# A change to a kernel

A Trainium2 kernel in raw Bass. Each change is traced through the code before it is run; then its result is given, and at the end why.

## The inputs

From the reference program:

~~~python
kernel_name = 'mk_vit_tower_d2_tok_img1024_r4_8d6f5a'
~~~

The reference program's inputs, by name, type and shape:

~~~text
x: float32 [32, 96, 96, 3]
L0_tok_W_proj: float32 [256, 768]
L0_tok_b_proj: float32 [256]
L0_tok_pos_emb: float32 [36, 256]
L0_attn_Wq: float32 [256, 256]
L0_attn_bq: float32 [256]
L0_attn_Wk: float32 [256, 256]
L0_attn_bk: float32 [256]
L0_attn_Wv: float32 [256, 256]
L0_attn_bv: float32 [256]
L0_attn_Wo: float32 [256, 256]
L0_attn_bo: float32 [256]
L0_ffn_base_w: float32 [256, 256]
L0_ffn_base_b: float32 [256]
L0_ffn_lora_A: float32 [256, 8]
L0_ffn_lora_B: float32 [8, 8, 256]
L0_ffn_router_w: float32 [8, 256]
L0_ffn_router_b: float32 [8]
L1_attn_Qw: float32 [256, 256]
L1_attn_Kw: float32 [256, 256]
L1_attn_Vw: float32 [256, 256]
L1_ffn_W_r: float32 [256, 256]
L1_ffn_W_k: float32 [256, 256]
L1_ffn_W_v: float32 [256, 256]
L1_ffn_mu_r: float32 [256]
L1_ffn_mu_k: float32 [256]
~~~

## The kernel

This version passes the check below. Parts that the changes do not touch are left out, as marked.

~~~python
from contextlib import ExitStack
import concourse.bass as bass
from concourse import mybir
F32 = mybir.dt.float32
BF16 = mybir.dt.bfloat16
F32R = mybir.dt.float32r
ALU = mybir.AluOpType
ACT = mybir.ActivationFunctionType
AX = mybir.AxisListType.X
P = 128
B, HW, C = 32, 96, 3
PATCH = 16
GRID = HW // PATCH
NTOK = GRID * GRID
PD = PATCH * PATCH * C
KC = PD // P
E = 256
KT = E // P
NH, DH = 16, 16
HPT = P // DH
NE, R = 8, 8
LORA_SCALING = 16.0 / R
LN_EPS = 1e-5
DEN_EPS = 1e-6
STEP_IMGS = 8
STEPS = B // STEP_IMGS
STOK = STEP_IMGS * NTOK
IMGS = [3, 3, 2]
U = len(IMGS)
T = [n * NTOK for n in IMGS]
OFF = [0, T[0], T[0] + T[1]]
TMAX = max(T)
NEG = -1e30
FB = 5
PE_BODY = """
    B_tr1.0 F_k0 F_k1 F_q0 B_tr1.1 F_q1 B_tr1.2 B_ffn0 B_ffn1 B_ffn2 P_tok0 B_z0 B_z1 F_v0 B_lora0
    B_lora1 F_v1 P_tok1 B_z2 F_v2 B_lora2 B_tr2.0 F_sc0 B_tr2.1 B_atv0 B_tr2.2 B_atv1 B_sc0 B_atv2
    B_sc1 B_pt0 B_sc2 F_sc1 B_pv0 B_pt1 B_pt2 P_tok2 B_pv1 B_pv2 F_den0 F_den1 F_sc2 B_tr3.0 P_tr0.0
    F_sc3 B_tr3.1 F_av0 F_sc4 B_tr3.2 B_rk0 B_rk1 B_rk2 B_out0 B_out1 F_wo0 F_sc5 F_av1 B_out2
    P_tr0.1 F_wo1 F_av2 P_tr0.2 F_wo2
"""
ACT_BODY = """
    B_ct1.0 B_ct1.1 P_x0 B_ct1.2 F_k0 F_k1 B_ffn0 P_x1 B_ffn1 F_q0 B_z0 B_ffn2 B_z1 F_q1 F_spr0 P_x2
    B_z2 B_ap2.0 B_ap2.1 B_ct2.0 B_ct2.1 B_ap2.2 B_atv0 B_ct2.2 F_spr1 B_atv1 B_sc0 B_atv2 B_pt0
    B_sc1 B_sc2 B_pt1 B_pt2 B_ap3.0 P_ap0.0 B_ct3.0 B_ap3.1 B_ct3.1 B_ap3.2 B_ct3.2 P_ct0.0 B_rk0
    B_rk1 P_ap0.1 B_rk2 F_ap1.0 P_ct0.1 P_ap0.2 P_ct0.2 F_ap1.1 F_ap1.2
"""
DVE_BODY = """
    B_ffn0 B_h2a0 B_lmax0 F_k0 B_lsub0 B_ffn1 B_lmax1 B_lsub1 B_lrec0 B_ffn2 B_gate0 B_lmax2 B_lrec1
    B_h2a1 B_gate1 B_z0 B_z1 B_lsub2 F_k1 F_q0 B_lrec2 P_tok0 B_h2a2 B_gate2 P_st0.0 B_lora0 B_z2
    B_st2.0 B_lora1 B_mv2.0 B_ve2.0 F_v0 B_st2.1 F_cum0 B_mv2.1 B_ve2.1 F_v1 B_lora2 B_st2.2 B_mv2.2
    B_ve2.2 F_q1 P_tok1 F_sc0 B_sc0 F_cum1 P_mv0.0 B_smax0 B_nmax0 P_st0.1 B_sc1 B_prec0 P_mv0.1
    B_smax1 B_nmax1 B_sc2 B_smax2 F_v2 B_nmax2 F_sc1 B_prec1 B_pv0 P_ve0.0 B_st3.0 B_mv3.0 B_prec2
# ... lines 54 to 58 left out
POOL_BODY = """
# ... lines 60 to 63 left out
def vit_tower_kernel(nc, a):
    out = a["out"].rearrange("b n e -> (b n) e")
    ctx = ExitStack()
    with ctx:
        def sb(name, shape, dt=F32):
            return ctx.enter_context(nc.sbuf_tensor(name, shape, dt))
        def sem(name):
            return ctx.enter_context(nc.semaphore(name))
        bank = [ctx.enter_context(nc.psum_tensor(f"bank{k}", [P, 512], F32)) for k in range(8)]
        names = ["L0_attn_Wk", "L0_attn_Wv", "L0_attn_Wq", "L0_attn_Wo",
                 "L1_attn_Qw", "L1_attn_Kw", "L1_attn_Vw", "L1_ffn_W_r", "L1_ffn_W_k", "L1_ffn_W_v"]
        wp_hi, wp_lo = sb("wp_hi", [P, KC, E], F32R), sb("wp_lo", [P, KC, E], F32R)
        WP_HALVES = [slice(0, KC // 2), slice(KC // 2, KC)]
        SPLIT = names[:3]
        w_hi = {n: sb(n + "_hi", [P, KT, E], F32R) for n in SPLIT}
        w_lo = {n: sb(n + "_lo", [P, KT, E], F32R) for n in SPLIT}
        wT = {n: sb(n + "_T", [P, KT, E]) for n in names[3:]}
        NCAT = E + NE + R
        wcat = sb("wcat", [P, KT, NCAT])
        G = sb("G", [P, KT, E])
        loraB = sb("loraB", [P, E])
        ident = sb("ident", [P, P])
        pos = sb("pos", [TMAX, E])
        bproj = sb("bproj", [TMAX, E])
        bv = sb("bv", [TMAX, E])
        bo = sb("bo", [TMAX, E])
        baseb = sb("baseb", [TMAX, E])
        routb = sb("routb", [TMAX, NE])
        bq = sb("bq", [P, KT])
        bk = sb("bk", [P, KT])
        bq1 = sb("bq1", [P, KT])
        bk1 = sb("bk1", [P, KT])
        nbq = sb("nbq", [P, KT])
        nbk = sb("nbk", [P, KT])
        mur = sb("mur", [P, KT])
        muk = sb("muk", [P, KT])
        mask01 = sb("mask01", [TMAX, TMAX])
        maskadd = sb("maskadd", [TMAX, TMAX])
        headmask = sb("headmask", [P, HPT])
        blockones = sb("blockones", [P, P])
        restart = sb("restart", [P, STOK])
        mhalf = sb("mhalf", [TMAX, 1])
        xT = sb("xT", [P, KC, STOK])
        x_hi, x_lo = sb("x_hi", [P, KC, STOK], F32R), sb("x_lo", [P, KC, STOK], F32R)
        xn0_hi, xn0_lo = sb("xn0_hi", [P, KT, STOK], F32R), sb("xn0_lo", [P, KT, STOK], F32R)
        hF = sb("hF", [TMAX, U, E])
        hbo = sb("hbo", [TMAX, U, E])
        kT = sb("kT", [P, KT, STOK])
        qT = sb("qT", [P, KT, STOK])
        qexp = sb("qexp", [P, KT, HPT, STOK])
        vpad = sb("vpad", [TMAX, U, NH // 2, 2, 2, DH])
        kcum = sb("kcum", [P, KT, STOK])
        kmin = kcum
        qk = sb("qk", [P, KT, STOK])
        qmin = qk
        rden = sb("rden", [P, KT, STOK])
        S = sb("S", [P, U, NH, TMAX])
        staged = S[:, :, :, :].rearrange("p u h t -> p (u h t)")
        wp_raw = staged[:, 0:KC * E].rearrange("p (c e) -> p c e", c=KC)
        w_raw = {n: staged[:, (KC + KT * j) * E:(KC + KT * (j + 1)) * E].rearrange("p (k e) -> p k e", k=KT)
                 for j, n in enumerate(SPLIT)}
        attnT = sb("attnT", [P, U, KT, TMAX])
        hB = sb("hB", [TMAX, U, E])
        hbb = sb("hbb", [TMAX, U, E])
        logit = sb("logit", [TMAX, U, NE])
        lmax = sb("lmax", [TMAX, U])
        lsub = sb("lsub", [TMAX, U, NE])
        lexp = sb("lexp", [TMAX, U, NE])
        lsum = sb("lsum", [TMAX, U])
        lrec = sb("lrec", [TMAX, U])
        gate = sb("gate", [TMAX, U, NE], BF16)
        mid = sb("mid", [TMAX, U, R])
        z = sb("z", [TMAX, U, P])
        zT = sb("zT", [P, U, TMAX])
        at = sb("at", [P, U, KT, TMAX])
        v1 = sb("v1", [TMAX, U, E])
        sm = sb("sm", [TMAX, U, TMAX])
        smax = sb("smax", [TMAX, U])
        nmax = sb("nmax", [TMAX, U])
        prob = sb("prob", [TMAX, U, TMAX])
        psm = sb("psm", [TMAX, U])
        prec = sb("prec", [TMAX, U])
# ... lines 146 to 154 left out
        xn_back = sb("xn_back", [TMAX, U, E])
        xnT_back = sb("xnT_back", [P, KT, STOK])
        class LN:
            def __init__(self, n):
# ... lines 159 to 163 left out
                self.rs = sb(f"ln{n}_rs", [TMAX, U])
                self.xn = xn_back if n else sb("xn_front", [TMAX, U, E])
                self.xnT = xnT_back if n else None
                self.stats_done = sem(f"ln{n}_stats_done")
                self.var_done = sem(f"ln{n}_var_done")
# ... lines 169 to 174 left out
        s = {n: sem(n) for n in [
            "wp_hi_ready", "wp_lo_ready", "w_hi_ready", "w_lo_ready", "cat_loaded", "lora_loaded", "pos_loaded", "bproj_loaded", "rows_loaded", "vecs_loaded",
            "const_step", "ident_ready", "masks_ready", "zeros_ready", "pos_ready", "bias1_ready",
            "g_mm", "g_ready", "wv_halved",
            "x_hi_ready", "x_lo_ready", "xn0_lo_ready", "tok_mm", "hF_ready", "k_mm", "k_min", "k_exp", "kT_ready",
            "q_mm", "q_min", "q_exp", "qT_ready", "v_mm", "vpad_ready", "qexp_ready", "qexp_pool", "kcum_ready",
            "qk_ready", "den_mm", "den_floor", "rden_ready", "s_mm", "s_masked", "av_mm", "attnT_ready",
            "wo_mm", "hbo_ready", "h1_ready",
            "ffn_mm", "logit_ready", "lmax_ready", "lsub_ready", "lexp_ready", "lrec_ready", "gate_ready",
# ... lines 184 to 192 left out
        TOK_BANK, K_BANK, Q_BANK, V_BANK, S_BANK, AV_BANK, WO_BANK = 0, [1, 2], [3, 4], [1, 2, 3], [1, 2], 3, 4
        DEN_BANK = [4, 3]
        def tr(n, u):
            b = TOK_BANK if n == 0 else FB + u
            return bank[b][:, 0:KT * T[u]].rearrange("p (k t) -> p k t", k=KT)
        block = ctx.enter_context(nc.Block())
        AHEAD = {"P": 1, "F": 0, "B": -1}
        def run(eng, steps, body, first={}):
            body = body.split()
            def turn(i, kinds):
                for name in body:
                    if name[0] in kinds:
                        j = i + AHEAD[name[0]]
                        if isinstance(j, int) and j == 0 and name in first:
                            first[name]()
                        steps[name[:-1].rstrip(".")](j, int(name[-1]))
# ... lines 209 to 215 left out
        def _(sp):
            def load_x(i, u):
                sp.dma_start(xT[:, :, OFF[u]:OFF[u] + T[u]],
                             a["x"][bass.ds(i * P, P), :, OFF[u]:OFF[u] + T[u]]).then_inc(x_loaded[u], 16)
            def load_w(n, dst, signal):
                sp.dma_start(dst, a[n].rearrange("(t p) n -> p t n", p=P)).then_inc(signal, 16)
            def row(dst, n, signal="rows_loaded"):
                v = a[n].rearrange("(o n) -> o n", o=1)
                sp.dma_start(dst, v.to_broadcast([TMAX, v.shape[1]])).then_inc(s[signal], 16)
            for j, h in enumerate(WP_HALVES):
                sp.dma_start(wp_raw[:, h, :], a["L0_tok_W_proj"].rearrange("(t p) n -> p t n", p=P)[:, h, :]
# ... lines 227 to 245 left out
                load_w(n, wT[n][:, :, :], w_loaded[n])
            def store(i):
                for u in range(U):
                    sp.wait_ge(s["out_ready"], U * i + u + 1)
                    sp.dma_start(out[bass.ds(i * STOK + OFF[u], T[u]), :],
                                 o_sb[0:T[u], u, :]).then_inc(out_stored[u], 16)
            def fetch(i):
                for u in range(U):
                    sp.wait_ge(s["x_lo_ready"], U * (i - 1) + u + 1)
                    load_x(i, u)
            fetch(1)
            with sp.Fori(1, STEPS - 1) as i:
                fetch(i + 1)
                store(i - 1)
            store(STEPS - 2)
            store(STEPS - 1)
            for u in range(U):
                sp.wait_ge(out_stored[u], 16 * STEPS + 1)
        @block.gpsimd
        def _(pool):
            nc.gpsimd.memset(ident[:, :], 0.0).then_inc(s["const_step"], 1)
            pool.wait_ge(s["const_step"], 1)
            nc.gpsimd.affine_select(ident[:, :], ident[:, :], pattern=[[-1, P]], compare_op=ALU.not_equal,
                                    fill=1.0, base=0, channel_multiplier=1).then_inc(s["ident_ready"], 1)
            c = [1]
            def link(ins):
                ins.then_inc(s["const_step"], 1)
                c[0] += 1
                pool.wait_ge(s["const_step"], c[0])
            nc.gpsimd.memset(mhalf[:, :], -0.5)
            nc.gpsimd.memset(mask01[:, :], 1.0)
            nc.gpsimd.memset(maskadd[:, :], 0.0)
            nc.gpsimd.memset(headmask[:, :], 1.0)
            link(nc.gpsimd.memset(blockones[:, :], 1.0))
            m01 = mask01[:, :].rearrange("p (b t) -> p b t", b=3)
            mad = maskadd[:, :].rearrange("p (b t) -> p b t", b=3)
            bl = blockones[:, :].rearrange("p (h d) -> p h d", h=HPT)
            hd = headmask[:, :]
            nc.gpsimd.affine_select(m01, m01, pattern=[[NTOK, 3], [1, NTOK]], compare_op=ALU.is_ge, fill=0.0,
                                    base=0, channel_multiplier=-1)
            nc.gpsimd.affine_select(mad, mad, pattern=[[-NTOK, 3], [-1, NTOK]], compare_op=ALU.is_ge, fill=NEG,
                                    base=0, channel_multiplier=1)
            nc.gpsimd.affine_select(hd, hd, pattern=[[-DH, HPT]], compare_op=ALU.is_ge, fill=0.0,
                                    base=0, channel_multiplier=1)
            link(nc.gpsimd.affine_select(bl, bl, pattern=[[-DH, HPT], [0, DH]], compare_op=ALU.is_ge, fill=0.0,
                                         base=0, channel_multiplier=1))
            nc.gpsimd.affine_select(m01, m01, pattern=[[-NTOK, 3], [0, NTOK]], compare_op=ALU.is_ge, fill=0.0,
                                    base=0, channel_multiplier=1)
            nc.gpsimd.affine_select(mad, mad, pattern=[[NTOK, 3], [0, NTOK]], compare_op=ALU.is_ge, fill=NEG,
                                    base=NTOK - 1, channel_multiplier=-1)
            nc.gpsimd.affine_select(hd, hd, pattern=[[DH, HPT]], compare_op=ALU.is_ge, fill=0.0,
                                    base=DH - 1, channel_multiplier=-1)
            nc.gpsimd.affine_select(bl, bl, pattern=[[DH, HPT], [0, DH]], compare_op=ALU.is_ge, fill=0.0,
                                    base=DH - 1, channel_multiplier=-1).then_inc(s["masks_ready"], 1)
            pool.wait_ge(s["pos_loaded"], 48)
            pool.wait_ge(s["bproj_loaded"], 16)
            nc.gpsimd.tensor_tensor(pos[:, :], pos[:, :], bproj[:, :], ALU.add).then_inc(s["pos_ready"], 1)
            def rstd(n, i, u):
                L, t, c = ln[n], T[u], U * i + u + 1
                pool.wait_ge(L.pre_done, c)
                nc.gpsimd.tensor_tensor(L.rs[0:t, u:u + 1], L.ve[0:t, u:u + 1], mhalf[0:t, :],
                                        ALU.pow).then_inc(L.rstd_done, 1)
                pool.wait_ge(L.rstd_done, 2 * U * i + 2 * u + 1)
                nc.gpsimd.tensor_tensor(L.nb[0:t, u:u + 1], L.nm[0:t, u:u + 1], L.rs[0:t, u:u + 1],
                                        ALU.mult).then_inc(L.rstd_done, 1)
            def f_x(i, u):
                if isinstance(i, int) and i == 0:
                    return
                o, t = OFF[u], T[u]
                pool.wait_ge(s["x_hi_ready"], U * i + u + 1)
                nc.gpsimd.tensor_tensor(x_lo[:, :, o:o + t], xT[:, :, o:o + t], x_hi[:, :, o:o + t].bitcast(F32),
                                        ALU.subtract).then_inc(s["x_lo_ready"], 1)
            def f_hbo(i, u):
                pool.wait_ge(s["hF_ready"], U * i + u + 1)
                if not (isinstance(i, int) and i == 0):
                    pool.wait_ge(s["h1_ready"], U * (i - 1) + u + 1)
                if isinstance(i, int) and i == 0 and u == 0:
                    pool.wait_ge(s["rows_loaded"], 16 * 4)
                nc.gpsimd.tensor_tensor(hbo[0:T[u], u, :], hF[0:T[u], u, :], bo[0:T[u], :],
                                        ALU.add).then_inc(s["hbo_ready"], 1)
            def f_hbb(i, u):
                pool.wait_ge(s["h1_ready"], U * i + u + 1)
                nc.gpsimd.tensor_tensor(hbb[0:T[u], u, :], hB[0:T[u], u, :], baseb[0:T[u], :],
                                        ALU.add).then_inc(s["hbb_ready"], 1)
            def b_xd(i, u):
                n = IMGS[u]
                pool.wait_ge(ln[3].xnT_ready, KT * (U * i + u + 1))
                for k in range(KT):
                    ins = nc.gpsimd.tensor_tensor(xd[:, u, k, 0:T[u]].rearrange("p (b t) -> p b t", b=n),
                                                  xs[:, u, k, 0:n, 1:NTOK + 1], xs[:, u, k, 0:n, 0:NTOK],
                                                  ALU.subtract)
                ins.then_inc(s["xd_ready"], 1)
            def spread(i, j):
                u, ft = j // KT, j % KT
                o, t = OFF[u], T[u]
                pool.wait_ge(s["qT_ready"], KT * i + ft + 1)
                nc.gpsimd.tensor_tensor(
                    qexp[:, ft, :, o:o + t], qT[:, ft:ft + 1, o:o + t].to_broadcast([P, HPT, t]),
                    headmask[:, :].rearrange("p (h o) -> p h o", o=1).to_broadcast([P, HPT, t]),
                    ALU.mult).then_inc(s["qexp_pool"], 1)
            def f_qk(i, ft):
                pool.wait_ge(s["qT_ready"], KT * i + ft + 1)
                pool.wait_ge(s["kcum_ready"], KT * i + ft + 1)
                nc.gpsimd.tensor_tensor(qk[:, ft, :], qT[:, ft, :], kcum[:, ft, :],
                                        ALU.mult).then_inc(s["qk_ready"], 1)
            def b_out(i, u):
                t = T[u]
                pool.wait_ge(s["rkv_ready"], U * i + u + 1)
                pool.wait_ge(out_stored[u], 16 * i + 1)
                nc.gpsimd.tensor_tensor(o_sb[0:t, u, :], rkv[0:t, u, :], hB[0:t, u, :],
                                        ALU.add).then_inc(s["out_ready"], 1)
            run(pool, {"F_qk": f_qk, "B_out": b_out, "P_x": f_x, "F_hbo": f_hbo, "F_hbb": f_hbb, "F_spread": spread, "B_xd": b_xd,
                       "P_rs0": lambda i, u: rstd(0, i, u), "F_rs1": lambda i, u: rstd(1, i, u),
                       "B_rs2": lambda i, u: rstd(2, i, u), "B_rs3": lambda i, u: rstd(3, i, u)},
                POOL_BODY)
        @block.tensor
        def _(pe):
            def w_g():
                qw, kw = wT["L1_attn_Qw"], wT["L1_attn_Kw"]
                pe.wait_ge(w_loaded["L1_attn_Qw"], 16)
                pe.wait_ge(w_loaded["L1_attn_Kw"], 16)
                for ft in range(KT):
                    for dt in range(KT):
                        ins = nc.tensor.matmul(bank[7][:, ft * E:(ft + 1) * E], qw[:, dt, ft * P:(ft + 1) * P],
                                               kw[:, dt, :], start=(dt == 0), stop=(dt == KT - 1))
                ins.then_inc(s["g_mm"], 1)
                for n in names[6:-1]:
                    pe.wait_ge(w_loaded[n], 16)
                pe.wait_ge(s["cat_loaded"], 16)
                pe.wait_ge(s["lora_loaded"], 16)
                pe.wait_ge(s["zeros_ready"], 1)
                pe.wait_ge(s["g_ready"], 1)
                pe.wait_ge(s["wv_halved"], 1)
            def product3(out_ap, pairs):
                terms = [(a[x], b[y]) for a, b in pairs for x, y in ((0, 0), (0, 1), (1, 0))]
                for n, (lhs, rhs) in enumerate(terms):
                    ins = nc.tensor.matmul(out_ap, lhs, rhs, start=(n == 0), stop=(n == len(terms) - 1))
                return ins
            def f_tok(i, u):
                o, t = OFF[u], T[u]
                if isinstance(i, int) and i == 0:
                    pe.wait_ge(s["wp_hi_ready"], len(WP_HALVES))
# ... lines 388 to 397 left out
            def turn_ln(n):
                def step(i, u):
                    pe.wait_ge(ln[n].xn_done, U * i + u + 1)
                    if n == 0:
                        if u:
                            pe.wait_ge(s["xn0_lo_ready"], U * i + u)
                        else:
                            pe.wait_ge(s["hF_ready"], U * i + U)
                    for k in range(KT):
                        ins = nc.tensor.transpose(tr(n, u)[:, k, :], ln[n].xn[0:T[u], u, k * P:(k + 1) * P],
                                                  ident[0:T[u], 0:T[u]])
                    ins.then_inc(ln[n].turned, 1)
                return step
            def wide(w, ft, b, done):
                product3(bank[b][:, 0:STOK],
                         [((w_hi[w][:, k, ft * P:(ft + 1) * P], w_lo[w][:, k, ft * P:(ft + 1) * P]),
                           (xn0_hi[:, k, :], xn0_lo[:, k, :])) for k in range(KT)]).then_inc(s[done], 1)
            def f_k(i, ft):
                if ft == 0:
                    pe.wait_ge(ln[0].xnT_ready, U * i + U)
                    pe.wait_ge(s["xn0_lo_ready"], U * i + U)
                    if isinstance(i, int) and i == 0:
                        pe.wait_ge(s["w_hi_ready"], len(SPLIT))
                        pe.wait_ge(s["w_lo_ready"], len(SPLIT))
                wide("L0_attn_Wk", ft, K_BANK[ft], "k_mm")
            def f_v(i, u):
                o, t, w = OFF[u], T[u], "L0_attn_Wv"
                pe.wait_ge(s["kT_ready" if u < KT else "qT_ready"], KT * i + (u % KT) + 1)
                product3(bank[V_BANK[u]][0:t, 0:E],
                         [((xn0_hi[:, k, o:o + t], xn0_lo[:, k, o:o + t]), (w_hi[w][:, k, :], w_lo[w][:, k, :]))
                          for k in range(KT)]).then_inc(s["v_mm"], 1)
            def f_q(i, ft):
                if ft == 1 and not (isinstance(i, int) and i == 0):
                    pe.wait_ge(s["h1_ready"], U * i)
                wide("L0_attn_Wq", ft, Q_BANK[ft], "q_mm")
            def f_sc(i, ju):
                u, ft = ju // KT, ju % KT
                if u == 0:
                    pe.wait_ge(s["qexp_ready"], KT * i + ft + 1)
                else:
                    pe.wait_ge(s["qexp_pool"], KT * (U - 1) * i + ju - KT + 1)
                for half in range(2):
                    j = 2 * ju + half
                    if j == 0:
                        pe.wait_ge(s["kT_ready"], KT * i + KT)
                    if j < 2:
                        pe.wait_ge(s["vpad_ready"], U * i + j + 1)
                    else:
                        pe.wait_ge(s["s_masked"], 12 * i + j - 1)
                    nc.tensor.matmul(
                        bank[S_BANK[j % 2]][0:T[u], 0:4 * T[u]].rearrange("p (h t) -> p h t", h=4),
                        kT[:, ft, OFF[u]:OFF[u] + T[u]],
                        qexp[:, ft, 4 * half:4 * half + 4, OFF[u]:OFF[u] + T[u]],
                        start=True, stop=True).then_inc(s["s_mm"], 1)
            def f_den(i, ft):
                pe.wait_ge(s["qk_ready"], KT * i + ft + 1)
                if ft == 1:
                    pe.wait_ge(s["vpad_ready"], U * i + U)
                nc.tensor.matmul(bank[DEN_BANK[ft]][:, 0:STOK], blockones[:, :], qk[:, ft, :],
                                 start=True, stop=True).then_inc(s["den_mm"], 1)
            def f_av(i, u):
                pe.wait_ge(s["s_masked"], 12 * i + 4 * u + 4)
                if u == 0:
                    pe.wait_ge(s["den_floor"], KT * i + KT)
                else:
                    pe.wait_ge(s["attnT_ready"], U * i + u)
                for ft in range(KT):
                    for e in range(2):
                        for r in range(4):
                            pair = 4 * ft + r
                            ins = nc.tensor.matmul(
                                bank[AV_BANK][32 * r:32 * r + 32, ft * T[u]:(ft + 1) * T[u]],
                                vpad[0:T[u], u, pair, e, :, :].rearrange("p a d -> p (a d)"),
                                S[0:T[u], u, 2 * pair + e, 0:T[u]], start=(e == 0), stop=(e == 1),
                                tile_position=(0, 32 * r))
                ins.then_inc(s["av_mm"], 1)
            def project(b, t, lhs, w, done):
                for k in range(KT):
                    ins = nc.tensor.matmul(bank[b][0:t, 0:w.shape[2]], lhs(k), w[:, k, :],
                                           start=(k == 0), stop=(k == KT - 1))
                ins.then_inc(s[done], 1)
            def f_wo(i, u):
                pe.wait_ge(s["attnT_ready"], U * i + u + 1)
                if u == 0:
                    if isinstance(i, int) and i == 0:
                        pe.wait_ge(w_loaded["L0_attn_Wo"], 16)
                else:
                    pe.wait_ge(s["h1_ready"], U * i + u)
                project(WO_BANK, T[u], lambda k: attnT[:, u, k, 0:T[u]], wT["L0_attn_Wo"], "wo_mm")
            def b_ffn(i, u):
                pe.wait_ge(ln[1].xnT_ready, U * i + u + 1)
                project(FB + u, T[u], lambda k: ln[1].xnT[:, k, OFF[u]:OFF[u] + T[u]], wcat, "ffn_mm")
            def b_z(i, u):
                pe.wait_ge(s["z_ready"], U * i + u + 1)
                pe.wait_ge(s["h2a_ready"], U * i + u + 1)
                nc.tensor.transpose(bank[FB + u][:, 0:T[u]], z[0:T[u], u, :],
                                    ident[0:T[u], 0:T[u]]).then_inc(s["z_turned"], 1)
            def b_lora(i, u):
                pe.wait_ge(s["zT_ready"], U * i + u + 1)
                nc.tensor.matmul(bank[FB + u][0:T[u], 0:E], zT[:, u, 0:T[u]], loraB[:, :],
                                 start=True, stop=True).then_inc(s["lora_mm"], 1)
            def b_atv(i, u):
                pe.wait_ge(ln[2].xnT_ready, U * i + u + 1)
                for ft in range(KT):
                    for k in range(KT):
                        nc.tensor.matmul(bank[FB + u][:, ft * T[u]:(ft + 1) * T[u]],
                                         G[:, k, ft * P:(ft + 1) * P], ln[2].xnT[:, k, OFF[u]:OFF[u] + T[u]],
                                         start=(k == 0), stop=(k == KT - 1))
                for k in range(KT):
                    ins = nc.tensor.matmul(bank[FB + u][0:T[u], E:2 * E], ln[2].xnT[:, k, OFF[u]:OFF[u] + T[u]],
                                           wT["L1_attn_Vw"][:, k, :], start=(k == 0), stop=(k == KT - 1))
                ins.then_inc(s["atv_mm"], 1)
            def b_sc(i, u):
                pe.wait_ge(s["at_ready"], U * i + u + 1)
                pe.wait_ge(s["v1_ready"], U * i + u + 1)
                for k in range(KT):
                    ins = nc.tensor.matmul(bank[FB + u][0:T[u], 0:T[u]], at[:, u, k, 0:T[u]],
                                           ln[2].xnT[:, k, OFF[u]:OFF[u] + T[u]],
                                           start=(k == 0), stop=(k == KT - 1))
                ins.then_inc(s["sc_mm"], 1)
            def b_pt(i, u):
                pe.wait_ge(s["prob_ready"], U * i + u + 1)
                nc.tensor.transpose(bank[FB + u][0:T[u], 0:T[u]], prob[0:T[u], u, 0:T[u]],
                                    ident[0:T[u], 0:T[u]]).then_inc(s["prob_turned"], 1)
            def b_pv(i, u):
                pe.wait_ge(s["probT_ready"], U * i + u + 1)
                nc.tensor.matmul(bank[FB + u][0:T[u], 0:E], probT[0:T[u], u, 0:T[u]], v1[0:T[u], u, :],
                                 start=True, stop=True).then_inc(s["pv_mm"], 1)
            def b_rk(i, u):
                pe.wait_ge(s["xr_ready"], U * i + u + 1)
                for k in range(KT):
                    nc.tensor.matmul(bank[FB + u][0:T[u], 0:E], xr[:, u, k, 0:T[u]],
                                     wT["L1_ffn_W_r"][:, k, :], start=(k == 0), stop=(k == KT - 1))
                pe.wait_ge(s["xk_ready"], U * i + u + 1)
                for ft in range(KT):
                    for k in range(KT):
                        ins = nc.tensor.matmul(bank[FB + u][:, E + ft * T[u]:E + (ft + 1) * T[u]],
                                               wT["L1_ffn_W_k"][:, k, ft * P:(ft + 1) * P],
                                               xk[:, u, k, 0:T[u]], start=(k == 0), stop=(k == KT - 1))
                ins.then_inc(s["rk_mm"], 1)
            def b_out(i, u):
                pe.wait_ge(s["kact_ready"], U * i + u + 1)
                pe.wait_ge(s["rt_ready"], U * i + u + 1)
                project(FB + u, T[u], lambda k: kact[:, u, k, 0:T[u]], wT["L1_ffn_W_v"], "kv_mm")
# ... lines 542 to 548 left out
        def _(act):
            def copy(dst, src):
                return nc.scalar.activation(dst, src, ACT.Copy)
            def w_g():
                act.wait_ge(s["g_mm"], 1)
                copy(G[:, :, :], bank[7][:, :].rearrange("p (k e) -> p k e", k=KT)).then_inc(s["g_ready"], 1)
                wv = wT["L1_ffn_W_v"]
                act.wait_ge(w_loaded["L1_ffn_W_v"], 16)
                nc.scalar.activation(wv[:, :, :], wv[:, :, :], ACT.Copy, scale=0.5).then_inc(s["wv_halved"], 1)
            def f_x(i, u):
                o, t = OFF[u], T[u]
                act.wait_ge(x_loaded[u], 16 * i + 16)
                copy(x_hi[:, :, o:o + t], xT[:, :, o:o + t]).then_inc(s["x_hi_ready"], 1)
            def f_x_later(i, u):
                if not (isinstance(i, int) and i == 0):
                    f_x(i, u)
            def apply_ln(n, h):
                def step(i, u):
                    L, t = ln[n], T[u]
                    act.wait_ge(L.rstd_done, 2 * (U * i + u + 1))
                    nc.scalar.activation(L.xn[0:t, u, :], h[0:t, u, :], ACT.Identity, bias=L.nb[0:t, u:u + 1],
                                         scale=L.rs[0:t, u:u + 1]).then_inc(L.xn_done, 1)
                return step
            def take_turned(n):
                def step(i, u):
                    act.wait_ge(ln[n].turned, U * i + u + 1)
                    if n == 0:
                        if not (isinstance(i, int) and i == 0):
                            act.wait_ge(s["v_mm"], U * i)
                        copy(xn0_hi[:, :, OFF[u]:OFF[u] + T[u]], tr(n, u)).then_inc(ln[n].xnT_ready, 1)
                    elif n == 3:
                        for k in range(KT):
                            copy(xs[:, u, k, 0:IMGS[u], 1:NTOK + 1],
                                 tr(n, u)[:, k, :].rearrange("p (b t) -> p b t", b=IMGS[u])
                                 ).then_inc(ln[n].xnT_ready, 1)
                    else:
                        copy(ln[n].xnT[:, :, OFF[u]:OFF[u] + T[u]], tr(n, u)).then_inc(ln[n].xnT_ready, 1)
                return step
            def feature_exp(name, banks, nbias, dst):
                def step(i, ft):
                    act.wait_ge(s[f"{name}_mm"], KT * i + ft + 1)
                    nc.scalar.activation(dst[:, ft, :], bank[banks[ft]][:, 0:STOK], ACT.Relu,
                                         bias=nbias[:, ft:ft + 1], scale=-1.0).then_inc(s[f"{name}_min"], 1)
                    act.wait_ge(s[f"{name}_min"], KT * i + ft + 1)
                    nc.scalar.activation(dst[:, ft, :], dst[:, ft, :], ACT.Exp, scale=-1.0
                                         ).then_inc(s[f"{name}_exp"], 1)
                return step
            def f_spread(i, ft):
                t = T[0]
                act.wait_ge(s["qT_ready"], KT * i + ft + 1)
                for h in range(HPT):
                    ins = nc.scalar.activation(qexp[:, ft, h, 0:t], qT[:, ft, 0:t], ACT.Copy,
                                               scale=headmask[:, h:h + 1])
                ins.then_inc(s["qexp_ready"], 1)
            def b_ffn(i, u):
                t = T[u]
                act.wait_ge(s["lsub_ready"], U * i + u + 1)
                nc.scalar.activation(lexp[0:t, u, :], lsub[0:t, u, :], ACT.Exp,
                                     accum_out=lsum[0:t, u:u + 1]).then_inc(s["lexp_ready"], 1)
            def b_z(i, u):
                act.wait_ge(s["z_turned"], U * i + u + 1)
                copy(zT[:, u, 0:T[u]], bank[FB + u][:, 0:T[u]]).then_inc(s["zT_ready"], 1)
            def b_atv(i, u):
                t = T[u]
                act.wait_ge(s["atv_mm"], U * i + u + 1)
                copy(at[:, u, :, 0:t], bank[FB + u][:, 0:KT * t].rearrange("p (k t) -> p k t", k=KT)
                     ).then_inc(s["at_ready"], 1)
                copy(v1[0:t, u, :], bank[FB + u][0:t, E:2 * E]).then_inc(s["v1_ready"], 1)
            def b_sc(i, u):
                t = T[u]
                act.wait_ge(s["nmax_ready"], U * i + u + 1)
                nc.scalar.activation(prob[0:t, u, 0:t], sm[0:t, u, 0:t], ACT.Exp, bias=nmax[0:t, u:u + 1],
                                     scale=float(E) ** -0.5, accum_out=psm[0:t, u:u + 1]
                                     ).then_inc(s["prob_ready"], 1)
            def b_pt(i, u):
                act.wait_ge(s["prob_turned"], U * i + u + 1)
                copy(probT[0:T[u], u, 0:T[u]], bank[FB + u][0:T[u], 0:T[u]]).then_inc(s["probT_ready"], 1)
            def b_rk(i, u):
                t = T[u]
                act.wait_ge(s["rk_mm"], U * i + u + 1)
                nc.scalar.activation(kact[:, u, :, 0:t],
                                     bank[FB + u][:, E:E + KT * t].rearrange("p (k t) -> p k t", k=KT),
                                     ACT.Relu).then_inc(s["krelu_ready"], 1)
                nc.scalar.activation(rt[0:t, u, :], bank[FB + u][0:t, 0:E], ACT.Tanh, scale=0.5
                                     ).then_inc(s["rt_ready"], 1)
                act.wait_ge(s["krelu_ready"], U * i + u + 1)
                nc.scalar.activation(kact[:, u, :, 0:t], kact[:, u, :, 0:t], ACT.Square
                                     ).then_inc(s["kact_ready"], 1)
# ... lines 637 to 644 left out
            run(act, {"P_x": f_x_later, "P_ap0": apply_ln(0, hF), "P_ct0": take_turned(0),
# ... lines 646 to 649 left out
                      "B_ct3": take_turned(3), "B_rk": b_rk}, ACT_BODY,
                {"F_k0": lambda: act.wait_ge(s["bias1_ready"], 1), "F_spr0": lambda: act.wait_ge(s["masks_ready"], 1),
                 "F_ap1.0": w_g})
        @block.vector
        def _(dve):
# ... lines 655 to 668 left out
            for u in range(U):
                o, t = OFF[u], T[u]
                dve.wait_ge(s["x_hi_ready"], u + 1)
                nc.vector.tensor_tensor(x_lo[:, :, o:o + t], xT[:, :, o:o + t], x_hi[:, :, o:o + t].bitcast(F32),
                                        ALU.subtract).then_inc(s["x_lo_ready"], 1)
            dve.wait_ge(s["pos_ready"], 1)
            def w_split():
# ... lines 676 to 679 left out
                dve.wait_ge(s["vecs_loaded"], 64)
                nc.vector.tensor_scalar(bk1[:, :], bk[:, :], 1.0, None, ALU.add)
                nc.vector.tensor_scalar(nbk[:, :], bk[:, :], -1.0, None, ALU.mult)
                nc.vector.tensor_scalar(nbq[:, :], bq[:, :], -1.0, None, ALU.mult)
                nc.vector.tensor_scalar(bq1[:, :], bq[:, :], 1.0, None, ALU.add).then_inc(s["bias1_ready"], 1)
                dve.wait_ge(s["bias1_ready"], 1)
                dve.wait_ge(s["zeros_ready"], 2)
                dve.wait_ge(s["rows_loaded"], 16 * 4)
                dve.wait_ge(s["masks_ready"], 1)
            def stats(n, h, h_ready):
                def step(i, u):
                    L, t = ln[n], T[u]
                    dve.wait_ge(h_ready, U * i + u + 1)
                    nc.vector.bn_stats(L.st[0:t, u, :], h[0:t, u, :]).then_inc(L.stats_done, 1)
                return step
            def mean_var(n):
                def step(i, u):
                    L, t = ln[n], T[u]
                    dve.wait_ge(s["pos_ready"], 1)
                    dve.wait_ge(L.stats_done, U * i + u + 1)
                    nc.vector.bn_aggr(L.mv[0:t, u, :], L.st[0:t, u, :]).then_inc(L.var_done, 1)
                return step
            def var_eps(n):
                def step(i, u):
                    L, t = ln[n], T[u]
                    dve.wait_ge(L.var_done, U * i + u + 1)
                    nc.vector.tensor_scalar(L.ve[0:t, u:u + 1], L.mv[0:t, u, 1:2], LN_EPS, None, ALU.add)
                    nc.vector.tensor_scalar(L.nm[0:t, u:u + 1], L.mv[0:t, u, 0:1], -1.0, None,
                                            ALU.mult).then_inc(L.pre_done, 1)
                return step
            def f_tok(i, u):
                t = T[u]
                dve.wait_ge(s["tok_mm"], U * i + u + 1)
                if not (isinstance(i, int) and i == 0):
                    dve.wait_ge(s["hbo_ready"], U * (i - 1) + u + 1)
                nc.vector.tensor_tensor(hF[0:t, u, :], bank[TOK_BANK][0:t, 0:E], pos[0:t, :],
                                        ALU.add).then_inc(s["hF_ready"], 1)
            def f_tr(i, u):
                o, t = OFF[u], T[u]
                dve.wait_ge(ln[0].xnT_ready, U * i + u + 1)
                nc.vector.tensor_tensor(xn0_lo[:, :, o:o + t], tr(0, u), xn0_hi[:, :, o:o + t].bitcast(F32),
                                        ALU.subtract).then_inc(s["xn0_lo_ready"], 1)
            def feature(name, banks, bias1, src, dst):
                def step(i, ft):
                    dve.wait_ge(s[f"{name}_exp"], KT * i + ft + 1)
                    nc.vector.scalar_tensor_tensor(out=dst[:, ft, :], in0=bank[banks[ft]][:, 0:STOK],
                                                   scalar=bias1[:, ft:ft + 1], in1=src[:, ft, :],
                                                   op0=ALU.add, op1=ALU.max).then_inc(s[f"{name}T_ready"], 1)
                return step
            feature_k = feature("k", K_BANK, bk1, kmin, kT)
            feature_q = feature("q", Q_BANK, bq1, qmin, qT)
            def f_v(i, u):
                t, b = T[u], V_BANK[u]
                dve.wait_ge(s["v_mm"], U * i + u + 1)
                for e in range(2):
                    ins = nc.vector.tensor_tensor(
                        vpad[0:t, u, :, e, e, :],
                        bank[b][0:t, 0:E].rearrange("p (j e d) -> p j e d", e=2, d=DH)[:, :, e, :],
                        bv[0:t, :].rearrange("p (j e d) -> p j e d", e=2, d=DH)[:, :, e, :], ALU.add)
                ins.then_inc(s["vpad_ready"], 1)
            def f_cum(i, ft):
                dve.wait_ge(s["kT_ready"], KT * i + ft + 1)
                nc.vector.tensor_tensor_scan(kcum[:, ft, :], restart[:, :], kT[:, ft, :], 0.0,
                                             ALU.mult, ALU.add).then_inc(s["kcum_ready"], 1)
            def f_sc(i, ju):
                u = ju // KT
                t = T[u]
                for half in range(2):
                    j = 2 * ju + half
                    j4 = j - 4 * u
                    dve.wait_ge(s["s_mm"], 12 * i + j + 1)
                    nc.vector.tensor_tensor(
                        S[0:t, u, 4 * j4:4 * j4 + 4, 0:t],
                        bank[S_BANK[j % 2]][0:t, 0:4 * t].rearrange("p (h t) -> p h t", h=4),
                        mask01[0:t, 0:t].rearrange("p (o t) -> p o t", o=1).to_broadcast([t, 4, t]),
                        ALU.mult).then_inc(s["s_masked"], 1)
            def f_fl(i, ft):
                dve.wait_ge(s["den_mm"], KT * i + ft + 1)
                nc.vector.tensor_scalar(rden[:, ft, :], bank[DEN_BANK[ft]][:, 0:STOK], DEN_EPS, None,
                                        ALU.max).then_inc(s["den_floor"], 1)
            def f_rc(i, ft):
                dve.wait_ge(s["den_floor"], KT * i + ft + 1)
                nc.vector.reciprocal(rden[:, ft, :], rden[:, ft, :]).then_inc(s["rden_ready"], 1)
            def f_av(i, u):
                o, t = OFF[u], T[u]
                dve.wait_ge(s["rden_ready"], KT * i + KT)
                dve.wait_ge(s["av_mm"], U * i + u + 1)
                nc.vector.tensor_tensor(attnT[:, u, :, 0:t],
                                        bank[AV_BANK][:, 0:KT * t].rearrange("p (k t) -> p k t", k=KT),
                                        rden[:, :, o:o + t], ALU.mult).then_inc(s["attnT_ready"], 1)
            def f_wo(i, u):
                t = T[u]
                dve.wait_ge(s["wo_mm"], U * i + u + 1)
                dve.wait_ge(s["hbo_ready"], U * i + u + 1)
                if not (isinstance(i, int) and i == 0):
                    dve.wait_ge(s["out_ready"], U * (i - 1) + u + 1)
                nc.vector.tensor_tensor(hB[0:t, u, :], bank[WO_BANK][0:t, 0:E], hbo[0:t, u, :],
                                        ALU.add).then_inc(s["h1_ready"], 1)
            def b_ffn(i, u):
                t, b, c = T[u], FB + u, U * i + u + 1
                dve.wait_ge(s["ffn_mm"], c)
                nc.vector.tensor_tensor(logit[0:t, u, :], bank[b][0:t, E:E + NE], routb[0:t, :],
                                        ALU.add).then_inc(s["logit_ready"], 1)
                nc.vector.tensor_scalar(mid[0:t, u, :], bank[b][0:t, E + NE:NCAT], LORA_SCALING, None,
                                        ALU.mult).then_inc(s["mid_ready"], 1)
            def b_lmax(i, u):
                t, c = T[u], U * i + u + 1
                dve.wait_ge(s["logit_ready"], c)
                nc.vector.tensor_reduce(lmax[0:t, u:u + 1], logit[0:t, u, :], AX, ALU.max
                                        ).then_inc(s["lmax_ready"], 1)
            def b_lsub(i, u):
                t, c = T[u], U * i + u + 1
                dve.wait_ge(s["lmax_ready"], c)
                nc.vector.tensor_scalar(lsub[0:t, u, :], logit[0:t, u, :], lmax[0:t, u:u + 1], None,
                                        ALU.subtract).then_inc(s["lsub_ready"], 1)
            def b_h2a(i, u):
                t, b, c = T[u], FB + u, U * i + u + 1
                dve.wait_ge(s["hbb_ready"], c)
                dve.wait_ge(s["ffn_mm"], c)
                nc.vector.tensor_tensor(hB[0:t, u, :], bank[b][0:t, 0:E], hbb[0:t, u, :],
                                        ALU.add).then_inc(s["h2a_ready"], 1)
            def b_lrec(i, u):
                t, c = T[u], U * i + u + 1
                dve.wait_ge(s["lexp_ready"], c)
                nc.vector.reciprocal(lrec[0:t, u:u + 1], lsum[0:t, u:u + 1]).then_inc(s["lrec_ready"], 1)
            def b_gate(i, u):
                t, c = T[u], U * i + u + 1
                dve.wait_ge(s["lrec_ready"], c)
                nc.vector.tensor_scalar(gate[0:t, u, :], lexp[0:t, u, :], lrec[0:t, u:u + 1], None,
                                        ALU.mult).then_inc(s["gate_ready"], 1)
            def b_z(i, u):
                t, c = T[u], U * i + u + 1
                dve.wait_ge(s["gate_ready"], c)
                dve.wait_ge(s["mid_ready"], c)
                nc.vector.tensor_tensor(
                    z[0:t, u, 0:NE * R].rearrange("p (e r) -> p e r", e=NE),
                    gate[0:t, u, :].rearrange("p (e o) -> p e o", o=1).to_broadcast([t, NE, R]),
                    mid[0:t, u:u + 1, :].to_broadcast([t, NE, R]), ALU.mult).then_inc(s["z_ready"], 1)
            def b_lora(i, u):
                t, c = T[u], U * i + u + 1
                dve.wait_ge(s["lora_mm"], c)
                dve.wait_ge(s["h2a_ready"], c)
                nc.vector.tensor_tensor(hB[0:t, u, :], bank[FB + u][0:t, 0:E], hB[0:t, u, :],
                                        ALU.add).then_inc(s["h2_ready"], 1)
            def b_sc(i, u):
                t, c = T[u], U * i + u + 1
                dve.wait_ge(s["sc_mm"], c)
                nc.vector.tensor_tensor(sm[0:t, u, 0:t], bank[FB + u][0:t, 0:t], maskadd[0:t, 0:t],
                                        ALU.add).then_inc(s["sm_ready"], 1)
            def b_smax(i, u):
                t, c = T[u], U * i + u + 1
                dve.wait_ge(s["sm_ready"], c)
                nc.vector.tensor_reduce(smax[0:t, u:u + 1], sm[0:t, u, 0:t], AX, ALU.max
                                        ).then_inc(s["smax_ready"], 1)
            def b_nmax(i, u):
                t, c = T[u], U * i + u + 1
                dve.wait_ge(s["smax_ready"], c)
                nc.vector.tensor_scalar(nmax[0:t, u:u + 1], smax[0:t, u:u + 1], -float(E) ** -0.5, None,
                                        ALU.mult).then_inc(s["nmax_ready"], 1)
            def b_prec(i, u):
                t, c = T[u], U * i + u + 1
                dve.wait_ge(s["prob_ready"], c)
                nc.vector.reciprocal(prec[0:t, u:u + 1], psm[0:t, u:u + 1]).then_inc(s["prec_ready"], 1)
            def b_pv(i, u):
                t, c = T[u], U * i + u + 1
                dve.wait_ge(s["prec_ready"], c)
                dve.wait_ge(s["pv_mm"], c)
                nc.vector.scalar_tensor_tensor(out=hB[0:t, u, :], in0=bank[FB + u][0:t, 0:E],
                                               scalar=prec[0:t, u:u + 1], in1=hB[0:t, u, :],
                                               op0=ALU.mult, op1=ALU.add).then_inc(s["h3_ready"], 1)
            def mix(name, dst, mu):
                def step(i, u):
                    n = IMGS[u]
                    dve.wait_ge(s["xd_ready"], U * i + u + 1)
                    for k in range(KT):
                        ins = nc.vector.scalar_tensor_tensor(
                            out=dst[:, u, k, 0:T[u]].rearrange("p (b t) -> p b t", b=n),
                            in0=xd[:, u, k, 0:T[u]].rearrange("p (b t) -> p b t", b=n), scalar=mu[:, k:k + 1],
                            in1=xs[:, u, k, 0:n, 0:NTOK], op0=ALU.mult, op1=ALU.add)
                    ins.then_inc(s[name], 1)
                return step
            def b_rkv(i, u):
                t, c = T[u], U * i + u + 1
                dve.wait_ge(s["kv_mm"], c)
                dve.wait_ge(s["rt_ready"], c)
                nc.vector.scalar_tensor_tensor(out=rkv[0:t, u, :], in0=rt[0:t, u, :], scalar=1.0,
                                               in1=bank[FB + u][0:t, 0:E], op0=ALU.add, op1=ALU.mult
                                               ).then_inc(s["rkv_ready"], 1)
            run(dve, {"P_tok": f_tok, "P_lo": f_tr, "F_v": f_v, "F_k": feature_k, "F_cum": f_cum,
# ... lines 869 to 879 left out
def kernel(**inputs):
# ... lines 881 to 885 left out
    x = host["x"].reshape(B, GRID, PATCH, GRID, PATCH, C).transpose(0, 1, 3, 2, 4, 5)
    x = x.reshape(STEPS, STOK, KC, P).transpose(0, 3, 2, 1).reshape(STEPS * P, KC, STOK)
    laid = {"x": x}
    for n in ("L0_tok_W_proj", "L0_attn_Wk", "L0_attn_Wv", "L0_attn_Wq", "L0_attn_Wo", "L1_attn_Qw", "L1_attn_Kw",
# ... lines 890 to 899 left out
    for name, v in laid.items():
        v = _np.ascontiguousarray(v)
        arrays[f"in_{name}_dram"] = v
        args[name] = nc.dram_tensor(f"in_{name}_dram", v.shape, _mybir.dt.from_np(v.dtype), kind="ExternalInput").ap()
    args["out"] = nc.dram_tensor("out_0_dram", (B, NTOK, E), F32, kind="ExternalOutput").ap()
# ... lines 905 to 908 left out
~~~

## The check

Each version is built for the chip and then run in the instruction-level simulator with its race detector on. The run must end, and the outputs must be finite and agree with the reference within bounds. A version can fail by a data race, a semaphore race, a deadlock, NaN or inf, wrong values, a read of memory that it has not written, or a refusal by the build. The simulator fills memory that was never written with NaN and refuses most reads of bytes that still belong to an earlier tile. The race detector takes semaphore waits and drains, with what follows from them, as order. Queue order serves between TensorE's matmuls and transposes, except in the row-tile case below; on another engine it does not order a compute instruction's write after an earlier compute instruction's read, whatever the distance. It also counts as data races, when nothing orders them, two engines on one PSUM bank and 32-partition quadrant, reads included; two matmuls from different row tiles of one tiling mode into one bank and quadrant; and two Pool instructions in which different Q7 cores both read or both write the same 16 partitions, the cores being counted from each operand's start partition. A wait on an engine's compute instruction covers its earlier compute instructions. Most reads of SBUF or PSUM bytes last written under another tensor's name are refused, padding included.

## Change 1, to the kernel above

~~~diff
--- before.py
+++ after.py
@@ -18,6 +18,8 @@
 KT = E // P
 NH, DH = 16, 16
 HPT = P // DH
+ROWS = 64
+HPR = ROWS // DH
 NE, R = 8, 8
 LORA_SCALING = 16.0 / R
 LN_EPS = 1e-5
@@ -99,7 +101,8 @@
         muk = sb("muk", [P, KT])
         mask01 = sb("mask01", [TMAX, TMAX])
         maskadd = sb("maskadd", [TMAX, TMAX])
-        headmask = sb("headmask", [P, HPT])
+        allheads = sb("allheads", [P, HPT])
+        headmask = sb("headmask", [P, HPR])
         blockones = sb("blockones", [P, P])
         restart = sb("restart", [P, STOK])
         mhalf = sb("mhalf", [TMAX, 1])
@@ -110,7 +113,7 @@
         hbo = sb("hbo", [TMAX, U, E])
         kT = sb("kT", [P, KT, STOK])
         qT = sb("qT", [P, KT, STOK])
-        qexp = sb("qexp", [P, KT, HPT, STOK])
+        qexp = sb("qexp", [P, KT, HPR, STOK])
         vpad = sb("vpad", [TMAX, U, NH // 2, 2, 2, DH])
         kcum = sb("kcum", [P, KT, STOK])
         kmin = kcum
@@ -275,12 +278,12 @@
             nc.gpsimd.memset(mhalf[:, :], -0.5)
             nc.gpsimd.memset(mask01[:, :], 1.0)
             nc.gpsimd.memset(maskadd[:, :], 0.0)
-            nc.gpsimd.memset(headmask[:, :], 1.0)
+            nc.gpsimd.memset(allheads[:, :], 1.0)
             link(nc.gpsimd.memset(blockones[:, :], 1.0))
             m01 = mask01[:, :].rearrange("p (b t) -> p b t", b=3)
             mad = maskadd[:, :].rearrange("p (b t) -> p b t", b=3)
             bl = blockones[:, :].rearrange("p (h d) -> p h d", h=HPT)
-            hd = headmask[:, :]
+            hd = allheads[:, :]
             nc.gpsimd.affine_select(m01, m01, pattern=[[NTOK, 3], [1, NTOK]], compare_op=ALU.is_ge, fill=0.0,
                                     base=0, channel_multiplier=-1)
             nc.gpsimd.affine_select(mad, mad, pattern=[[-NTOK, 3], [-1, NTOK]], compare_op=ALU.is_ge, fill=NEG,
@@ -295,8 +298,10 @@
                                     base=NTOK - 1, channel_multiplier=-1)
             nc.gpsimd.affine_select(hd, hd, pattern=[[DH, HPT]], compare_op=ALU.is_ge, fill=0.0,
                                     base=DH - 1, channel_multiplier=-1)
-            nc.gpsimd.affine_select(bl, bl, pattern=[[DH, HPT], [0, DH]], compare_op=ALU.is_ge, fill=0.0,
-                                    base=DH - 1, channel_multiplier=-1).then_inc(s["masks_ready"], 1)
+            link(nc.gpsimd.affine_select(bl, bl, pattern=[[DH, HPT], [0, DH]], compare_op=ALU.is_ge, fill=0.0,
+                                         base=DH - 1, channel_multiplier=-1))
+            nc.gpsimd.tensor_tensor(headmask[:, :], allheads[:, 0:HPR], allheads[:, HPR:HPT],
+                                    ALU.add).then_inc(s["masks_ready"], 1)
             pool.wait_ge(s["pos_loaded"], 48)
             pool.wait_ge(s["bproj_loaded"], 16)
             nc.gpsimd.tensor_tensor(pos[:, :], pos[:, :], bproj[:, :], ALU.add).then_inc(s["pos_ready"], 1)
@@ -340,8 +345,8 @@
                 o, t = OFF[u], T[u]
                 pool.wait_ge(s["qT_ready"], KT * i + ft + 1)
                 nc.gpsimd.tensor_tensor(
-                    qexp[:, ft, :, o:o + t], qT[:, ft:ft + 1, o:o + t].to_broadcast([P, HPT, t]),
-                    headmask[:, :].rearrange("p (h o) -> p h o", o=1).to_broadcast([P, HPT, t]),
+                    qexp[:, ft, :, o:o + t], qT[:, ft:ft + 1, o:o + t].to_broadcast([P, HPR, t]),
+                    headmask[:, :].rearrange("p (h o) -> p h o", o=1).to_broadcast([P, HPR, t]),
                     ALU.mult).then_inc(s["qexp_pool"], 1)
             def f_qk(i, ft):
                 pool.wait_ge(s["qT_ready"], KT * i + ft + 1)
@@ -436,18 +441,17 @@
                     pe.wait_ge(s["qexp_ready"], KT * i + ft + 1)
                 else:
                     pe.wait_ge(s["qexp_pool"], KT * (U - 1) * i + ju - KT + 1)
+                if ju == 0:
+                    pe.wait_ge(s["kT_ready"], KT * i + KT)
+                    pe.wait_ge(s["vpad_ready"], U * i + 2)
+                else:
+                    pe.wait_ge(s["s_masked"], 12 * i + 2 * ju)
                 for half in range(2):
                     j = 2 * ju + half
-                    if j == 0:
-                        pe.wait_ge(s["kT_ready"], KT * i + KT)
-                    if j < 2:
-                        pe.wait_ge(s["vpad_ready"], U * i + j + 1)
-                    else:
-                        pe.wait_ge(s["s_masked"], 12 * i + j - 1)
                     nc.tensor.matmul(
                         bank[S_BANK[j % 2]][0:T[u], 0:4 * T[u]].rearrange("p (h t) -> p h t", h=4),
-                        kT[:, ft, OFF[u]:OFF[u] + T[u]],
-                        qexp[:, ft, 4 * half:4 * half + 4, OFF[u]:OFF[u] + T[u]],
+                        kT[ROWS * half:ROWS * (half + 1), ft, OFF[u]:OFF[u] + T[u]],
+                        qexp[ROWS * half:ROWS * (half + 1), ft, :, OFF[u]:OFF[u] + T[u]],
                         start=True, stop=True).then_inc(s["s_mm"], 1)
             def f_den(i, ft):
                 pe.wait_ge(s["qk_ready"], KT * i + ft + 1)
@@ -596,7 +600,7 @@
             def f_spread(i, ft):
                 t = T[0]
                 act.wait_ge(s["qT_ready"], KT * i + ft + 1)
-                for h in range(HPT):
+                for h in range(HPR):
                     ins = nc.scalar.activation(qexp[:, ft, h, 0:t], qT[:, ft, 0:t], ACT.Copy,
                                                scale=headmask[:, h:h + 1])
                 ins.then_inc(s["qexp_ready"], 1)
~~~

### Trace

1. The hunks, in order.
- `ROWS = 64`, `HPR = ROWS // DH` = 4.
- New `allheads` [128, 8]; `headmask` shrinks to [128, 4].
- `qexp` shrinks to [128, 2, 4, 288].
- The memset of 1.0 and the view `hd` move from `headmask` to `allheads`.
- The last `bl` select goes through `link` (`const_step`); a new Pool add writes `headmask` and carries `masks_ready`.
- Pool `spread` broadcasts over 4 head slots.
- PE `f_sc`: waits on `kT_ready`, `vpad_ready`, `s_masked` move ahead of the loop; each matmul takes 64 partitions of `kT` and `qexp`; outputs stay in banks 1 and 2.
- ScalarE `f_spread` loops over 4 slots.

2. Contents of the masks. The two `hd` selects keep column h where p − 16h ≥ 0 and 15 − p + 16h ≥ 0, so `allheads[p, h]` is 1 exactly when p // 16 = h. The add gives `headmask[p, c] = allheads[p, c] + allheads[p, c+4]`. Partition 5: head 0, column 0 set. Partition 70: head 4, `allheads[70, 4]` = 1, column 0 set. Partition 127: head 7, column 3 set. Each row holds a single 1, at column (p // 16) mod 4. All four columns of all 128 partitions are written under the name `headmask`.

3. Order on Pool. Does the add read `allheads` before the last `hd` select has landed? `const_step` runs 1 (ident memset), 2 (link after `blockones` memset, behind the `allheads` memset), 3 (link after the first selects), 4 (new link). Each `link` is followed at once by `pool.wait_ge(s["const_step"], c[0])`, so each value has one producer. The fourth increment sits on the `bl` select, which follows the second `hd` select; a wait on an engine's compute instruction covers its earlier compute instructions. The wait for 4 orders the add after both. All three operands of the add start at partition 0, so each Q7 core keeps its own 16 partitions, and all are float32 in SBUF.

4. `masks_ready`. It is still incremented once, now by the add, the last mask instruction. Waiters: `"F_spr0": lambda: act.wait_ge(s["masks_ready"], 1)` and `dve.wait_ge(s["masks_ready"], 1)` in `w_split`. Both now cover `mask01`, `maskadd`, `blockones` and `headmask`. Does Pool's own `spread` read `headmask` unordered after the add? It waits on `qT_ready`, raised by VectorE's `feature_q` from bank data and `bq1`, written in `w_split`, which ends with the `masks_ready` wait. The call site of `w_split` is left out. A printed chain also exists: `pos_ready` is raised by the Pool instruction after the add, and `dve.wait_ge(s["pos_ready"], 1)` stands before VectorE's `run`, so every `qT_ready` increment follows the add. The neighbour after the add, the `pos` add, touches only `pos` and `bproj`.

5. Values of the scores. `qexp[p, ft, c, t] = qT[p, ft, t] * headmask[p, c]`. For half 0 the contraction runs over partitions 0..63; slot c is nonzero only on 16c..16c+15, giving head c of tile ft. For half 1 it runs over 64..127; slot c is nonzero on 64+16c.., giving head 4+c. VectorE stores j into `S[0:t, u, 4 * j4:4 * j4 + 4, 0:t]` with j4 = 2ft + half, heads 8ft + 4·half + c, which matches the heads computed. Writers of `qexp`: ScalarE columns 0:108 for 4 slots; Pool columns `o:o + t` for the other u, by the counts PE waits on (`qexp_pool` 4i+1..4i+4 for ju 2..5). The reads cover the same four slots.

6. Legality of the tiled matmul. `lhsT` is [64, 108] and `rhs` [64, 4, 108], both starting at partition 0 or both at 64; the output is [108, 432], under 512 fp32 columns. The Trainium skill, "TensorE: Matmul & The Clock Gate", states that the row tile is set by where the operands start, at 0/32/64/96, and the column tile by the output's start. Starts 0 and 64 with output start 0 satisfy it. No `tile_position` is passed; the same page gives slicing the operands as the way to land in a row group. For u = 2 the shapes are [64, 72] and 288 columns.

7. Row tiles and banks. Can two row tiles write one bank unordered? j % 2 = half, so row tile 0 always writes bank 1 and row tile 64 always writes bank 2. The pair runs concurrently in different banks. Each is `start=True, stop=True`, a complete group.

8. Neighbours on PE in banks 1 and 2. Before `F_sc0`: `F_v0` (bank 1) and `F_v1` (bank 2). `vpad_ready >= U*i + 2` follows VectorE's `f_v`, which waits on `v_mm`, so both V matmuls and both evacuations are complete; at i = 0 the value is 2, at i = 3 it is 11. `F_k0`, `F_k1` in the same banks are covered by `kT_ready >= 2i + 2`. After `F_sc5`: the next `F_k0`, `F_k1` write banks 1 and 2, behind `F_av2`, which waits for `s_masked >= 12i + 12`, so all twelve scores are computed and read out. Other neighbours use banks 0 and 3 to 7.

9. Moved waits. Old: j ≥ 2 waited for `s_masked >= 12i + j − 1`, that is 2ju − 1 and 2ju. New: 12i + 2ju for both halves. Trip i = 0: ju = 1 waits for 2 (j = 0, 1 read), ju = 3 for 6, ju = 5 for 10. Trip i = 3, ju = 5: 46. The overwrite of bank 1 at j = 10 needs j = 8 read (count 9) and bank 2 at j = 11 needs count 10; both are met. For ju = 0 the old values U·i+1 and U·i+2 merge into the larger. No wait is weakened.

10. Deadlock from stronger waits? In the old code the second half of the same step already blocked on the same value, so PE left each step no earlier. What is new: matmul j = 2ju now waits for `s_masked` 2ju, raised when VectorE finishes j = 2ju − 1, the second half of its `f_sc(ju − 1)`. That needs `s_mm >= 12i + 2ju`, supplied by PE's previous step, and sits before any wait on j = 2ju in VectorE's order. For ju = 0, `F_v1` precedes `F_sc0` in `DVE_BODY` and needs `v_mm` from PE's earlier `F_v1`. No cycle forms.

11. `s_mm` counting. The two matmuls overlap in different row tiles and each adds 1. Could value 12i + 2ju + 1 be met by half 1 first? The TensorE page cited in step 6 states that matmuls start and end in program order, tiled ones included, so the first increment belongs to half 0. The residual doubt is how strictly the detector treats two increments from different row tiles.

12. Overwrite of `qexp` on the next trip. The writers wait on `qT_ready` of trip i+1, which follows `q_mm`, a PE instruction issued after `F_av2` of trip i and its wait for `s_masked >= 12i + 12`. All score reads are therefore complete. SBUF use falls: `qexp` drops from 18432 to 9216 bytes per partition, the masks add 16.

13. Weighing. No fault was found in values, counts, banks or space. The riskiest new access is the pair of row-tile matmuls, closed by `bank[S_BANK[j % 2]]`, which gives each row tile its own bank, with `s_masked >= 12 * i + 2 * ju` guarding reuse. The remaining risks are a build refusal of the 64-row tile or a semaphore complaint on `s_mm`. The forecast is a pass.

Verdict before the run: it passes the check (chance of passing: 82 in 100).

### Result

The version passed the check. It also gave the right result on a Trainium2 chip.

## Why change 1 passed

A near version failed with a data race:

~~~text
RaceCondition: Serialization hazard (Pool instruction with Q7 core 4 reading SBUF partitions 64-79 then Pool instruction with Q7 core 0 reading SBUF partitions 64-79): the earlier instruction is Pool instruction #14 and engine Pool is only synchronized with Pool instructions through #12 when the current instruction issues; two Q7 cores both reading, or both writing, the same 16 SBUF partitions at the same time can corrupt data and hang the Pool engine (seen on trn2 hardware). Make the Pool engine wait for the earlier instruction's completion before it issues the current one.
Earlier instruction:
[cut]
~~~

From that version to this one:

~~~diff
--- before.py
+++ after.py
@@ -102,4 +102,5 @@
         mask01 = sb("mask01", [TMAX, TMAX])
         maskadd = sb("maskadd", [TMAX, TMAX])
+        allheads = sb("allheads", [P, HPT])
         headmask = sb("headmask", [P, HPR])
         blockones = sb("blockones", [P, P])
@@ -278,18 +279,16 @@
             nc.gpsimd.memset(mask01[:, :], 1.0)
             nc.gpsimd.memset(maskadd[:, :], 0.0)
-            nc.gpsimd.memset(headmask[:, :], 1.0)
+            nc.gpsimd.memset(allheads[:, :], 1.0)
             link(nc.gpsimd.memset(blockones[:, :], 1.0))
             m01 = mask01[:, :].rearrange("p (b t) -> p b t", b=3)
             mad = maskadd[:, :].rearrange("p (b t) -> p b t", b=3)
             bl = blockones[:, :].rearrange("p (h d) -> p h d", h=HPT)
-            hd = headmask[:, :]
+            hd = allheads[:, :]
             nc.gpsimd.affine_select(m01, m01, pattern=[[NTOK, 3], [1, NTOK]], compare_op=ALU.is_ge, fill=0.0,
                                     base=0, channel_multiplier=-1)
             nc.gpsimd.affine_select(mad, mad, pattern=[[-NTOK, 3], [-1, NTOK]], compare_op=ALU.is_ge, fill=NEG,
                                     base=0, channel_multiplier=1)
-            for r in range(P // ROWS):
-                nc.gpsimd.affine_select(hd[r * ROWS:(r + 1) * ROWS, :], hd[r * ROWS:(r + 1) * ROWS, :],
-                                        pattern=[[-DH, HPR]], compare_op=ALU.is_ge, fill=0.0,
-                                        base=0, channel_multiplier=1)
+            nc.gpsimd.affine_select(hd, hd, pattern=[[-DH, HPT]], compare_op=ALU.is_ge, fill=0.0,
+                                    base=0, channel_multiplier=1)
             link(nc.gpsimd.affine_select(bl, bl, pattern=[[-DH, HPT], [0, DH]], compare_op=ALU.is_ge, fill=0.0,
                                          base=0, channel_multiplier=1))
@@ -298,10 +297,10 @@
             nc.gpsimd.affine_select(mad, mad, pattern=[[NTOK, 3], [0, NTOK]], compare_op=ALU.is_ge, fill=NEG,
                                     base=NTOK - 1, channel_multiplier=-1)
-            for r in range(P // ROWS):
-                nc.gpsimd.affine_select(hd[r * ROWS:(r + 1) * ROWS, :], hd[r * ROWS:(r + 1) * ROWS, :],
-                                        pattern=[[DH, HPR]], compare_op=ALU.is_ge, fill=0.0,
-                                        base=DH - 1, channel_multiplier=-1)
-            nc.gpsimd.affine_select(bl, bl, pattern=[[DH, HPT], [0, DH]], compare_op=ALU.is_ge, fill=0.0,
-                                    base=DH - 1, channel_multiplier=-1).then_inc(s["masks_ready"], 1)
+            nc.gpsimd.affine_select(hd, hd, pattern=[[DH, HPT]], compare_op=ALU.is_ge, fill=0.0,
+                                    base=DH - 1, channel_multiplier=-1)
+            link(nc.gpsimd.affine_select(bl, bl, pattern=[[DH, HPT], [0, DH]], compare_op=ALU.is_ge, fill=0.0,
+                                         base=DH - 1, channel_multiplier=-1))
+            nc.gpsimd.tensor_tensor(headmask[:, :], allheads[:, 0:HPR], allheads[:, HPR:HPT],
+                                    ALU.add).then_inc(s["masks_ready"], 1)
             pool.wait_ge(s["pos_loaded"], 48)
             pool.wait_ge(s["bproj_loaded"], 16)
~~~

The mask setup on Pool is where the near version broke. The check counts Q7 cores from each operand's start partition and refuses two unordered Pool instructions in which different cores both read, or both write, the same 16 partitions, whatever the tensors.

The near version ran `affine_select` on `hd[r * ROWS:(r + 1) * ROWS, :]`. At r = 1 the operand starts at partition 64, so core 0 reads 64-79. The earlier instruction, #14, is cut from the message; it is likely the `m01` or `mad` select, whose 108 partitions from 0 put core 4 on 64-79, with no `link` in between.

Those selects also stand unlinked in the passing kernel. There every mask operand starts at partition 0: `hd = allheads[:, :]`, and `headmask` is formed from the column slices `allheads[:, 0:HPR]` and `allheads[:, HPR:HPT]`. The new `link` on the `bl` select orders that add after both `hd` selects.

The rule comes from the check and the message. The near version on a chip: not run.

The 64-row score matmuls hold because `bank[S_BANK[j % 2]]` gives each row tile its own bank.

The trace in hindsight. Step 3 decided the Pool side: "All three operands of the add start at partition 0", with `const_step` at 4 ordering the add. Steps 7 to 9 decided the PSUM side. Step 13 ranked the row-tile pair as the riskiest access, while the failing near version points to the mask setup; a shared bank for the two halves is not run.

The result settles two doubts: the build accepts 64-row operands without `tile_position`, and the detector accepts both `s_mm` increments. Step 5 rested on the left-out `POOL_BODY` for which `spread` calls run; steps 8 and 12 rested on the left-out part of `run` for the order of trips.

To carry over. When a change adds or reslices a Pool instruction, check each operand's start partition against the unsynchronized Pool instructions around it, on any tensor: a slice starting at 64 beside an operand that starts at 0 and reaches past partition 64 puts two Q7 cores on the same 16 partitions.
